# A change to a kernel

A Trainium2 kernel in raw Bass. Each change is traced through the code before it is run; then its result is given, and at the end why.

## The inputs

The reference program's inputs, by name, type and shape:

~~~text
x: float32 [4, 512, 256]
ctx_1024: float32 [4, 512, 256]
mask_1x1xSxS2_ik0: int32 [1, 1, 512, 512]
L0_xattn_Wq: float32 [256, 256]
L0_xattn_bq: float32 [256]
L0_xattn_Wk: float32 [256, 256]
L0_xattn_bk: float32 [256]
L0_xattn_Wv: float32 [256, 256]
L0_xattn_bv: float32 [256]
L0_xattn_Er: float32 [512, 16]
L0_ffn_router_w: float32 [8, 256]
L0_ffn_w1: float32 [8, 1024, 256]
L0_ffn_b1: float32 [8, 1024]
L0_ffn_w2: float32 [8, 256, 1024]
L0_ffn_b2: float32 [8, 256]
L1_xattn_w_q: float32 [256, 256]
L1_xattn_w_k: float32 [256, 256]
L1_xattn_w_v: float32 [256, 256]
L1_xattn_w_o: float32 [256, 256]
L1_ffn_w_gate: float32 [1024, 256]
L1_ffn_w_up: float32 [1024, 256]
L1_ffn_w_down: float32 [256, 1024]
~~~

## The kernel

This version passes the check below. Parts that the changes do not touch are left out, as marked.

~~~python
from contextlib import ExitStack
import concourse.bass as bass
from concourse import mybir
ALU = mybir.AluOpType
ACT = mybir.ActivationFunctionType
AX = mybir.AxisListType
F32 = mybir.dt.float32
BF16 = mybir.dt.bfloat16
I32 = mybir.dt.int32
U32 = mybir.dt.uint32
P = 128
B, S, D = 4, 512, 256
TOK = B * S
TT = TOK // P
DK = D // P
HEADS, DH = 16, 16
NBH = B * HEADS
# ... lines 18 to 23 stand in the diff
PIECES = 6
KP = PIECES * DH
RING = 4
GROUP = 4
ROUND = 2 * GROUP
VW = DH + 1
CG = 32
# ... lines 31 to 33 left out
def wait(eng, sem, value):
    if isinstance(value, int) and value <= 0:
        return
    eng.wait_ge(sem, value)
def build(nc, a, out):
    top = ExitStack()
    def dram(name, shape, dt):
# ... lines 41 to 46 stand in the diff
            return nc.alloc_semaphore(name)
        def sb(ctx, name, shape, dt=F32):
            return ctx.enter_context(nc.sbuf_tensor(name, shape, dt))
        def banks(ctx, name, n, dt=F32):
            return [ctx.enter_context(nc.psum_tensor(f"{name}{i}", [P, 512], dt)) for i in range(n)]
        x = sb(top, "x", [P, TT, D])
        xn = sb(top, "xn", [P, TT, D])
        xnT = sb(top, "xnT", [P, DK, TOK])
# ... lines 55 to 60 stand in the diff
                mv = sb(ctx, f"mv{tag}", [P, TT, 2])
                ve = sb(ctx, f"ve{tag}", [P, TT])
                sd = sb(ctx, f"sd{tag}", [P, TT])
                rs = sb(ctx, f"rs{tag}", [P, TT])
                t1 = sb(ctx, f"t1{tag}", [P, TT])
                t2 = sb(ctx, f"t2{tag}", [P, TT])
                ps = banks(ctx, f"lnps{tag}", 4)
                s_stat, s_var, s_sd, s_rs = (sem(f"s_{n}{tag}") for n in ("stat", "var", "sd", "rs"))
                s_xn, s_tr, s_ev = (sem(f"s_{n}{tag}") for n in ("xn", "tr", "ev"))
                block = ctx.enter_context(nc.Block())
                @block.vector
                def _(dve):
# ... lines 73 to 81 left out
                    nc.vector.tensor_scalar(ve[:, :], mv[:, :, 1], LN_EPS, None, ALU.add).then_inc(s_var, 1)
                    dve.wait_ge(s_sd, 1)
                    nc.vector.reciprocal(rs[:, :], sd[:, :]).then_inc(s_rs, 1)
                    dve.wait_ge(s_rs, 1)
                    nc.vector.tensor_tensor(t1[:, :], rs[:, :], rs[:, :], ALU.mult).then_inc(s_rs, 1)
# ... lines 87 to 97 left out
                def _(act):
                    act.wait_ge(s_var, 2)
                    nc.scalar.activation(sd[:, :], ve[:, :], ACT.Sqrt).then_inc(s_sd, 1)
                    for u in range(B * DK):
                        c, dk = divmod(u, DK)
                        act.wait_ge(s_tr, u + 1)
                        nc.scalar.copy(xnT[:, dk, c * S:(c + 1) * S], ps[u % 4][:, :]).then_inc(s_ev, 1)
                @block.tensor
                def _(pe):
                    if load_x:
                        pe.wait_ge(s_const, 32)
                    for u in range(B * DK):
                        c, dk = divmod(u, DK)
                        pe.wait_ge(s_xn, NI * (c + 1))
                        wait(pe, s_ev, u - 3)
                        for j in range(NI):
                            tr = nc.tensor.transpose(ps[u % 4][:, j * P:(j + 1) * P],
                                                     xn[:, c * NI + j, dk * P:(dk + 1) * P], ident[:, :])
                        tr.then_inc(s_tr, 1)
        def project(tag, w_q, w_k, w_v, b_q, b_k, b_v, V, ctxT):
            with ExitStack() as ctx:
# ... lines 119 to 126 left out
                s_w, s_mm, s_full, s_r1, s_p2, s_p3 = (sem(f"s_{n}{tag}") for n in ("w", "mm", "full", "r1", "p2", "p3"))
# ... lines 128 to 170 left out
                def _(act):
                    act.wait_ge(s_w, 16 * loads)
                    for g, (qk, c, eh) in enumerate(units):
                        act.wait_ge(s_mm, g + 1)
                        wait(act, s_p3, g - 1)
                        if g >= 2:
                            act.wait_ge(s_out[g % 2], STORES * (g // 2))
                        if b_q is not None:
                            bias = bqk[:, qk, eh:eh + 1]
                            nc.scalar.activation(full[:, g % 2, :], ps[g % 4][:, :], ACT.Identity, bias=bias)
                            nc.scalar.activation(pieces[:, g % 2, 0, :], ps[g % 4][:, :], ACT.Identity,
                                                 bias=bias).then_inc(s_full, 1)
                        else:
                            nc.scalar.copy(full[:, g % 2, :], ps[g % 4][:, :])
                            nc.scalar.copy(pieces[:, g % 2, 0, :], ps[g % 4][:, :]).then_inc(s_full, 1)
# ... lines 186 to 412 left out
                def _(pool):
                    pool.wait_ge(vals.s_zero, 3)
                    def step(n, r, it):
                        if r % GROUP == 0 and (h := group_of(n, r, it, 0)):
                            vals.spread_values(pool, *h)
                    run_heads(pool, 0, NBH - 1, step)
# ... lines 419 to 442 left out
        def masked_attention(mask_bias, maskT, identb):
# ... lines 444 to 446 left out
            with ExitStack() as ctx:
# ... lines 448 to 458 left out
                psM = ctx.enter_context(nc.psum_tensor("mpsM", [P, 1024], BF16))
# ... lines 460 to 465 left out
                def _(sp):
                    def step(n, r, it):
                        if h := stage_of(n, r, it, LOAD):
                            m, slot, turn = h
                            wait(sp, s_bmm, NI * (m - RING + 1))
                            load_head(sp, m, qk[slot][0:KP, :], s_qk[slot])
                    run_heads(sp, -LOAD, last, step)
                @block.tensor
                def _(pe):
                    pe.wait_ge(s_one, RING)
                    def step(n, r, it):
# ... lines 477 to 481 left out
                        for i in range(NI):
# ... lines 483 to 494 left out
                            if rows and i == 1:
# ... lines 496 to 498 left out
                                for k in range(NI):
                                    tr = nc.tensor.transpose(psM[KP:KP + 3, k * P:(k + 1) * P], mp[:, slot, k, 0:3], identb[:, :])
# ... lines 501 to 509 left out
                def _(pool):
                    pool.wait_ge(s_one, RING + 1)
                    pool.wait_ge(vals.s_zero, 3)
                    def step(n, r, it):
                        if r % GROUP == 0 and (h := group_of(n, r, it, 0)):
                            vals.spread_values(pool, *h)
                        if h := stage_of(n, r, it, SOFT):
                            m, slot, turn = h
# ... lines 518 to 532 left out
                def _(dve):
# ... lines 534 to 537 left out
                    def step(n, r, it):
                        if h := stage_of(n, r, it, SOFT):
                            m, slot, turn = h
                            wait(dve, s_soft, NI * m)
                            for i in range(NI):
                                dve.wait_ge(s_smm, NI * m + i + 1)
                                dve.sem_inc(s_seen, 1)
                                nc.vector.tensor_tensor_reduce(
                                    out=unused[:, i, :], in0=psS[i % 2][:, :], in1=mask_bias[:, i, :], scale=1.0, scalar=-3.0e38,
                                    op0=ALU.add, op1=ALU.max, accum_out=mx[:, slot, i:i + 1]).then_inc(s_soft, 1)
                        if r % GROUP == 2 and (h := group_of(n, r, it, 2)):
                            vals.divide(dve, *h)
                    run_heads(dve, -LOAD, last, step)
                @block.scalar
                def _(act):
                    def step(n, r, it):
# ... lines 554 to 556 left out
                        if late and r % GROUP == 0:
                            g, par = group_of(n, r, it, 0)
                            wait(act, vals.s_pv, NI * (g - 1))
                        for j in range(NI):
                            if late:
                                m, slot, turn = late
                                act.wait_ge(s_bmm, NI * m + j + 1)
                                nc.scalar.activation(PT[r][:, j, :], psB[j % 2][:, :], ACT.Exp, scale=1.0 / 4).then_inc(s_exp, 1)
                            if rows and j == 2:
                                m, slot, turn = rows
                                act.wait_ge(s_mt, m + 1)
                                nc.scalar.copy(qk[slot][KP:KM, 0:S], psM[KP:KM, 0:S]).then_inc(s_row, 1)
# ... lines 569 to 574 stand in the diff
            attn = xn[:, :, :].rearrange("p t d -> p (t d)").rearrange("p (m i d) -> p m i d", i=NI, d=DH)
            with ExitStack() as c0:
                ErP = sb(c0, "ErP", [KP, S], BF16)
                with ExitStack() as c1:
                    er = sb(c1, "er", [KP, S])
                    ep = sb(c1, "ep", [KP, 2, S])
                    eb = sb(c1, "eb", [KP, 3, S], BF16)
                    above = sb(c1, "above", [P, P])
                    s_er, s_above, s_cc, s_es, s_pick = (sem(f"s_{n}") for n in ("er", "above", "cc", "es", "pick"))
                    block = c1.enter_context(nc.Block())
                    @block.sync
                    def _(sp):
                        sp.dma_start(x[:, :, :], a["x"].rearrange("b (i p) d -> p (b i) d", p=P)).then_inc(s_const, 16)
                        sp.dma_start(ident[:, :], a["ident"]).then_inc(s_const, 16)
                        sp.dma_start(ctxT[:, :, :], a["ctxT"].rearrange("(k p) t -> p k t", p=P)).then_inc(s_ctx, 16)
# ... lines 590 to 595 stand in the diff
                            sp.dma_start(ErP[rows, :], eb[rows, piece, :]).then_inc(s_pick, 16)
# ... lines 597 to 602 stand in the diff
                        dve.wait_ge(s_const, 32)
                        nc.vector.tensor_copy(identb[:, :], ident[:, :]).then_inc(s_cc, 1)
                        dve.wait_ge(s_er, 16)
                        nc.vector.tensor_copy(eb[:, 0, :], er[:, :]).then_inc(s_es, 1)
                        dve.wait_ge(s_es, 1)
                        nc.vector.tensor_tensor(ep[:, 0, :], er[:, :], eb[:, 0, :], ALU.subtract).then_inc(s_es, 1)
# ... lines 609 to 611 left out
                        nc.vector.tensor_tensor(ep[:, 1, :], ep[:, 0, :], eb[:, 1, :], ALU.subtract).then_inc(s_es, 1)
# ... lines 613 to 618 left out
            def add_attention():
                s_res = sem("s_res")
                with nc.Block() as block:
                    @block.vector
                    def _(dve):
                        for b in range(B):
                            to = x[:, b * NI:(b + 1) * NI, :].rearrange("p i (h d) -> p i h d", d=DH)
                            src = attn[:, b * HEADS:(b + 1) * HEADS, :, :].rearrange("p h i d -> p i h d")
                            for i in range(NI):
                                nc.vector.tensor_tensor(to[:, i], to[:, i], src[:, i], ALU.add).then_inc(s_res, 1)
# ... lines 629 to 635 stand in the diff
                mask_bias = sb(c2, "mask_bias", [P, NI, S])
                maskT = sb(c2, "maskT", [P, NI, S], BF16)
                with ExitStack() as c3:
                    mask = sb(c3, "mask", [P, 2, NI, S], I32)
                    s_mask, s_mb = sem("s_mask"), sem("s_mb")
                    block = c3.enter_context(nc.Block())
                    @block.sync
                    def _(sp):
                        for n, name in enumerate(("mask", "maskT")):
                            sp.dma_start(mask[:, n, :, :], a[name].rearrange("a b (i p) s -> p (a b i) s", p=P)).then_inc(s_mask, 16)
                    @block.vector
                    def _(dve):
                        dve.wait_ge(s_mask, 32)
                        for n, to in enumerate((mask_bias, maskT)):
                            nc.vector.tensor_scalar(to[:, :, :], mask[:, n, :, :], 0.0, NEG, ALU.is_equal, ALU.mult).then_inc(s_mb, 1)
                masked_attention(mask_bias, maskT, identb)
            out_projection(nc, a, sem, sb, banks, x, attn, ident)
        layer_norm("d")
        ffn(nc, a, sem, sb, banks, x, xn, ident, out)
def out_projection(nc, a, sem, sb, banks, x, attn, ident):
    with ExitStack() as ctx:
        w = sb(ctx, "wo", [P, DK, D])
        aN = sb(ctx, "aN", [P, TT, D])
        aT = sb(ctx, "aT", [P, DK, TOK])
        pt = banks(ctx, "opt", 4)
        po = banks(ctx, "opo", 4)
        s_w, s_n, s_tr, s_ev, s_mm, s_x = (sem(f"s_op{n}") for n in ("w", "n", "tr", "ev", "mm", "x"))
        block = ctx.enter_context(nc.Block())
        @block.sync
        def _(sp):
            sp.dma_start(w[:, :, :], a["L1_WoT"].rearrange("(k p) e -> p k e", p=P)).then_inc(s_w, 16)
        @block.vector
        def _(dve):
            for t in range(TT):
                b, i = divmod(t, NI)
                nc.vector.tensor_copy(aN[:, t, :].rearrange("p (h d) -> p h d", d=DH),
                                      attn[:, b * HEADS:(b + 1) * HEADS, i, :]).then_inc(s_n, 1)
            for t in range(TT):
                dve.wait_ge(s_mm, t + 1)
                nc.vector.tensor_tensor(x[:, t, :], po[t % 4][:, 0:D], x[:, t, :], ALU.add).then_inc(s_x, 1)
        @block.tensor
        def _(pe):
            pe.wait_ge(s_w, 16)
            for c in range(B):
                for dk in range(DK):
                    u = c * DK + dk
                    pe.wait_ge(s_n, NI * (c + 1))
                    wait(pe, s_ev, u - 3)
                    for j in range(NI):
                        tr = nc.tensor.transpose(pt[u % 4][:, j * P:(j + 1) * P], aN[:, c * NI + j, dk * P:(dk + 1) * P], ident[:, :])
                    tr.then_inc(s_tr, 1)
                pe.wait_ge(s_ev, DK * (c + 1))
                for j in range(NI):
                    t = c * NI + j
                    wait(pe, s_x, t - 3)
                    for dk in range(DK):
                        mm = nc.tensor.matmul(po[t % 4][:, 0:D], aT[:, dk, t * P:(t + 1) * P], w[:, dk, :],
                                              start=(dk == 0), stop=(dk == DK - 1))
                    mm.then_inc(s_mm, 1)
        @block.scalar
        def _(act):
            for u in range(B * DK):
# ... lines 698 to 845 stand in the diff
        ws = sb(ctx, "ws", [P, 3])
        identb = sb(ctx, "identb", [P, P], BF16)
        with ExitStack() as c1:
            w = [sb(c1, f"wf{n}", [P, 2 * F]) for n in range(3)]
            r1 = sb(c1, "wr1", [P, 2 * F])
            r2 = sb(c1, "wr2", [P, 2 * F])
            asum = sb(c1, "asum", [P, 3])
            scale = sb(c1, "wscale", [P, 3])
            ones = sb(c1, "onesPP", [P, P])
            pm = banks(c1, "pm", 1)[0]
            s_w = [sem(f"s_fw{n}") for n in range(3)]
            s_one, s_sum, s_mm, s_sc, s_q = (sem(f"s_f{n}") for n in ("one", "sum", "mm", "sc", "q"))
            block = c1.enter_context(nc.Block())
            @block.sync
            def _(sp):
                for n, name in enumerate(("gateT", "upT", "downT")):
                    free = F if n < 2 else D
                    sp.dma_start(w[n][:, :].rearrange("p (k f) -> p k f", f=free),
                                 a[name].rearrange("(k p) f -> p k f", p=P)).then_inc(s_w[n], 16)
            @block.tensor
            def _(pe):
                pe.wait_ge(s_one, 1)
                pe.wait_ge(s_sum, 3)
                nc.tensor.matmul(pm[:, 0:3], ones[:, :], asum[:, :], start=True, stop=True).then_inc(s_mm, 1)
# ... lines 870 to 895 left out
        ys = sb(ctx, "ys", [P, TT])
# ... lines 897 to 911 left out
        ptx = [ctx.enter_context(nc.psum_tensor(f"ptx{i}", [P, F], BF16)) for i in range(2)]
        py = banks(ctx, "pfy", 2)
        s_a, s_s, s_r, s_xq, s_tr, s_ev = (sem(f"s_g{n}") for n in ("a", "s", "r", "xq", "tr", "ev"))
        s_g, s_u, s_si, s_h, s_ha, s_hs, s_hr, s_hq, s_ht, s_he, s_y, s_o = (
            sem(f"s_h{n}") for n in ("g", "u", "si", "h", "ha", "hs", "hr", "hq", "ht", "he", "y", "o"))
        s_st = [sem(f"s_st{i}") for i in range(2)]
        block = ctx.enter_context(nc.Block())
# ... lines 919 to 970 left out
        def _(sp):
            for t in range(TT):
                sp.wait_ge(s_o, t + 1)
                sp.dma_start(out_v[t], y[t % 2][:, :]).then_inc(s_st[t % 2], 16)
            for i in range(2):
                sp.wait_ge(s_st[i], 16 * TT // 2)
        @block.tensor
        def _(pe):
            for c in range(B):
                pe.wait_ge(s_xq, NI * (c + 1))
                wait(pe, s_ev, c - 1)
                for dk in range(DK):
                    for j in range(NI):
                        tr = nc.tensor.transpose(ptx[c % 2][:, (dk * NI + j) * P:(dk * NI + j + 1) * P],
                                                 xq[:, c * NI + j, dk * P:(dk + 1) * P], identb[:, :])
                tr.then_inc(s_tr, 1)
            def gate_up(t):
# ... lines 988 to 990 left out
                for n in range(2):
                    wait(pe, s_si, 2 * (t - 1) + n + 1)
                    for dk in range(DK):
                        mm = nc.tensor.matmul(pg[n][:, :], xqT[:, dk, t * P:(t + 1) * P], gq[:, dk, n * 512:(n + 1) * 512],
# ... lines 995 to 997 left out
                    for dk in range(DK):
                        mm = nc.tensor.matmul(pu[n][:, :], xqT[:, dk, t * P:(t + 1) * P], uq[:, dk, n * 512:(n + 1) * 512],
# ... lines 1000 to 1002 left out
            for t in range(TT):
# ... lines 1004 to 1008 left out
                for f in range(FB):
                    tr = nc.tensor.transpose(ptx[i][:, f * P:(f + 1) * P], hq[i][:, f * P:(f + 1) * P], identb[:, :])
# ... lines 1011 to 1013 left out
                for f in range(FB):
                    mm = nc.tensor.matmul(py[i][:, 0:D], hqT[i][:, f * P:(f + 1) * P], dq[:, f, :],
                                          start=(f == 0), stop=(f == FB - 1))
                mm.then_inc(s_y, 1)
        @block.scalar
        def _(act):
            for c in range(B):
                act.wait_ge(s_tr, c + 1)
                nc.scalar.copy(xqT[:, :, c * S:(c + 1) * S], ptx[c % 2][:, :].rearrange("p (k s) -> p k s", s=S)).then_inc(s_ev, 1)
            act.wait_ge(s_s, 3)
            def hidden_out(t):
                act.wait_ge(s_ht, t + 1)
                wait(act, s_y, t - 1)
                nc.scalar.copy(hqT[t % 2][:, :], ptx[t % 2][:, :]).then_inc(s_he, 1)
            for t in range(TT):
                wait(act, s_h, 2 * (t - 1))
                for n in range(2):
                    act.wait_ge(s_g, 2 * t + n + 1)
# ... lines 1032 to 1036 left out
def kernel(**inputs):
    import numpy as np
    import concourse.bacc as bacc
    from concourse.bass_utils import run_bass_kernel_spmd
# ... lines 1041 to 1046 stand in the diff
        "mask": g["mask_1x1xSxS2_ik0"], "maskT": t(g["mask_1x1xSxS2_ik0"]),
        "above": np.triu(np.ones((P, P), np.float32), 1),
        "ident": np.eye(P, dtype=np.float32),
        "iota": np.ascontiguousarray(np.broadcast_to(np.arange(E, dtype=np.float32), (P, E))),
        "L0_WqT": t(g["L0_xattn_Wq"]), "L0_WkT": t(g["L0_xattn_Wk"]), "L0_WvT": t(g["L0_xattn_Wv"]),
# ... lines 1052 to 1058 stand in the diff
    }
    nc = bacc.Bacc("TRN2", target_bir_lowering=False, num_devices=1)
    aps = {n: nc.dram_tensor(f"in_{n}", v.shape, mybir.dt.from_np(v.dtype), kind="ExternalInput").ap()
           for n, v in arrays.items()}
    out = nc.dram_tensor("out", (B, S, D), F32, kind="ExternalOutput").ap()
# ... lines 1064 to 1066 left out
~~~

## The check

Each version is built for the chip and then run in the instruction-level simulator with its race detector on. The run must end, and the outputs must be finite and agree with the reference within bounds. A version can fail by a data race, a semaphore race, a deadlock, NaN or inf, wrong values, a read of memory that it has not written, or a refusal by the build. The simulator fills memory that was never written with NaN and refuses most reads of bytes that still belong to an earlier tile. The race detector takes semaphore waits and drains, with what follows from them, as order. Queue order serves between TensorE's matmuls and transposes, except in the row-tile case below; on another engine it does not order a compute instruction's write after an earlier compute instruction's read, whatever the distance. It also counts as data races, when nothing orders them, two engines on one PSUM bank and 32-partition quadrant, reads included; two matmuls from different row tiles of one tiling mode into one bank and quadrant; and two Pool instructions in which different Q7 cores both read or both write the same 16 partitions, the cores being counted from each operand's start partition. A wait on an engine's compute instruction covers its earlier compute instructions. Most reads of SBUF or PSUM bytes last written under another tensor's name are refused, padding included.

## Change 1, to the kernel above

~~~diff
--- before.py
+++ after.py
@@ -18,6 +18,8 @@
 NI = S // P
 E, F, TOPK = 8, 1024, 2
 FB = F // P
+SLOT_TILES = (TOK * TOPK + E * (P - 1)) // P
+W1_ROW = DK * F + FB
 NEG = -2.0 ** 100
 LN_EPS = 1e-5
 MAGIC = 1.5 * 2.0 ** 23
@@ -41,6 +43,8 @@
         return nc.dram_tensor(name, shape, dt)
     packed = dram("packed", (PIECES, B, D, 2, S), BF16)
     REL_W = sum(w for unit in CAUSAL_UNITS for _, _, w in unit)
+    slots_in = dram("slots_in", (SLOT_TILES * P, D), F32)
+    slots_out = dram("slots_out", (SLOT_TILES * P, D), F32)
     rel = [dram(f"rel_{r}", (P, REL_W), F32) for r in range(RING)]
     with top:
         def sem(name):
@@ -55,6 +59,7 @@
         ident = sb(top, "ident", [P, P])
         s_const = sem("s_const")
         s_ctx = sem("s_ctx")
+        s_zeroed = sem("s_zeroed")
         def layer_norm(tag, load_x=False):
             with ExitStack() as ctx:
                 stats = sb(ctx, f"stats{tag}", [P, TT, 6])
@@ -569,6 +574,7 @@
                     run_heads(act, -LOAD, last, step)
         with ExitStack() as ctx:
             ctxT = sb(ctx, "ctxT", [P, DK, TOK])
+            zero_row = sb(ctx, "zero_row", [P, D])
             V = sb(ctx, "V", [P, NBH, NI, VW])
             identb = sb(ctx, "identb0", [P, P], BF16)
             dmask = sb(ctx, "dmask", [P, P], BF16)
@@ -590,6 +596,9 @@
                         er_t = a["ErT"].tensor
                         sp.dma_start(er[:, :], bass.AP(er_t, 0, [[0, PIECES], [S, DH], [1, S]])).then_inc(s_er, 16)
                         sp.dma_start(above[:, :], a["above"]).then_inc(s_above, 16)
+                        sp.wait_ge(s_cc, 1)
+                        sp.dma_start(slots_in[:, :].rearrange("(n p) d -> p n d", p=P),
+                                     zero_row[:, :].unsqueeze(1).broadcast_to([P, SLOT_TILES, D])).then_inc(s_zeroed, 16)
                         sp.wait_ge(s_es, 5)
                         for g, piece in enumerate(LK):
                             rows = slice(g * DH, (g + 1) * DH)
@@ -597,6 +606,7 @@
                         sp.wait_ge(s_pick, 16 * PIECES)
                     @block.vector
                     def _(dve):
+                        nc.vector.memset(zero_row[:, :], 0.0).then_inc(s_cc, 1)
                         nc.vector.memset(V[:, :, :, DH:VW], 1.0).then_inc(s_cc, 1)
                         dve.wait_ge(s_above, 16)
                         nc.vector.tensor_scalar(dmask[:, :], above[:, :], NEG, None, ALU.mult).then_inc(s_cc, 1)
@@ -629,7 +639,7 @@
             with nc.cleanup_on_exit():
                 add_attention()
                 layer_norm("b")
-                moe(nc, a, sem, sb, banks, x, xnT, ident)
+                moe(nc, a, sem, sb, banks, x, xn, xnT, ident, slots_in, slots_out, s_zeroed)
             layer_norm("c")
             project("c", a["L1_WqT"], a["L1_WkT"], a["L1_WvT"], None, None, None, V, ctxT)
             with ExitStack() as c2:
@@ -698,148 +708,298 @@
                 c, dk = divmod(u, DK)
                 act.wait_ge(s_tr, u + 1)
                 nc.scalar.copy(aT[:, dk, c * S:(c + 1) * S], pt[u % 4][:, :]).then_inc(s_ev, 1)
-def moe(nc, a, sem, sb, banks, x, xnT, ident):
+def moe(nc, a, sem, sb, banks, x, xn, xnT, ident, slots_in, slots_out, s_zeroed):
     with ExitStack() as ctx:
-        wtok = sb(ctx, "wtok", [P, TT, E])
-        with ExitStack() as c1:
-            rw = sb(c1, "rw", [P, DK, E])
-            iota = sb(c1, "iota", [P, E])
-            lg = sb(c1, "lg", [P, TT, E])
-            best = sb(c1, "best", [P, TT, 8])
-            bidx = sb(c1, "bidx", [P, TT, 8], U32)
-            idx = sb(c1, "idx", [P, TT, 8])
-            d12 = sb(c1, "d12", [P, TT])
-            e12 = sb(c1, "e12", [P, TT])
-            p1 = sb(c1, "p1", [P, TT])
-            p2 = sb(c1, "p2", [P, TT])
-            den = sb(c1, "den", [P, TT])
-            oh = sb(c1, "oh", [P, 2, TT, E])
-            pl = banks(c1, "pl", 1)[0]
-            s_w, s_mm, s_lg, s_b, s_i, s_d, s_e, s_p, s_oh = (sem(f"s_ro{n}") for n in ("w", "mm", "lg", "b", "i", "d", "e", "p", "oh"))
-            block = c1.enter_context(nc.Block())
-            @block.sync
-            def _(sp):
-                sp.dma_start(rw[:, :, :], a["routerT"].rearrange("(k p) e -> p k e", p=P)).then_inc(s_w, 16)
-                sp.dma_start(iota[:, :], a["iota"]).then_inc(s_w, 16)
-            @block.tensor
-            def _(pe):
-                pe.wait_ge(s_w, 32)
-                for t in range(TT):
-                    for dk in range(DK):
-                        mm = nc.tensor.matmul(pl[:, t * E:(t + 1) * E], xnT[:, dk, t * P:(t + 1) * P], rw[:, dk, :],
-                                              start=(dk == 0), stop=(dk == DK - 1))
-                mm.then_inc(s_mm, 1)
-            @block.scalar
-            def _(act):
-                act.wait_ge(s_d, 1)
-                nc.scalar.activation(e12[:, :], d12[:, :], ACT.Exp).then_inc(s_e, 1)
-            @block.vector
-            def _(dve):
-                dve.wait_ge(s_mm, 1)
-                nc.vector.tensor_copy(lg[:, :, :].rearrange("p t e -> p (t e)"), pl[:, 0:TT * E]).then_inc(s_lg, 1)
-                dve.wait_ge(s_lg, 1)
-                for t in range(TT):
-                    nc.vector.max(best[:, t, :], lg[:, t, :]).then_inc(s_b, 1)
-                for t in range(TT):
-                    dve.wait_ge(s_b, t + 1)
-                    last = nc.vector.max_index(bidx[:, t, :], best[:, t, :], lg[:, t, :])
-                last.then_inc(s_i, 1)
-                nc.vector.tensor_tensor(d12[:, :], best[:, :, 1], best[:, :, 0], ALU.subtract).then_inc(s_d, 1)
-                dve.wait_ge(s_i, 1)
-                nc.vector.tensor_copy(idx[:, :, :], bidx[:, :, :]).then_inc(s_i, 1)
-                dve.wait_ge(s_e, 1)
-                nc.vector.tensor_scalar(den[:, :], e12[:, :], 1.0, None, ALU.add).then_inc(s_p, 1)
-                dve.wait_ge(s_p, 1)
-                nc.vector.reciprocal(p1[:, :], den[:, :]).then_inc(s_p, 1)
-                dve.wait_ge(s_p, 2)
-                nc.vector.tensor_tensor(p2[:, :], e12[:, :], p1[:, :], ALU.mult).then_inc(s_p, 1)
-                dve.wait_ge(s_i, 2)
-                dve.wait_ge(s_w, 32)
-                for n in range(2):
-                    nc.vector.tensor_tensor(oh[:, n, :, :], iota[:, :].unsqueeze(1).broadcast_to([P, TT, E]),
-                                            idx[:, :, n:n + 1].broadcast_to([P, TT, E]), ALU.is_equal).then_inc(s_oh, 1)
-                dve.wait_ge(s_p, 3)
-                for n, p in enumerate((p1, p2)):
-                    dve.wait_ge(s_oh, n + 1)
-                    nc.vector.tensor_tensor(oh[:, n, :, :], oh[:, n, :, :], p[:, :].unsqueeze(2).broadcast_to([P, TT, E]),
-                                            ALU.mult).then_inc(s_oh, 1)
-                dve.wait_ge(s_oh, 4)
-                nc.vector.tensor_tensor(wtok[:, :, :], oh[:, 0, :, :], oh[:, 1, :, :], ALU.add).then_inc(s_oh, 1)
-        w1 = [sb(ctx, f"w1_{i}", [P, DK, F]) for i in range(2)]
-        w2 = [sb(ctx, f"w2_{i}", [P, FB, D]) for i in range(2)]
-        b1 = [sb(ctx, f"b1_{i}", [P, FB]) for i in range(2)]
-        b2 = [sb(ctx, f"b2_{i}", [1, D]) for i in range(2)]
-        ones = sb(ctx, "ones1", [1, P])
-        hT = [sb(ctx, f"hT{i}", [P, FB, S]) for i in range(2)]
-        ph = banks(ctx, "ph", 4)
-        py = banks(ctx, "py", 2)
-        s_w = [sem(f"s_moew{i}") for i in range(2)]
-        s_h, s_g, s_y, s_x, s_one = (sem(f"s_moe{n}") for n in ("h", "g", "y", "x", "one"))
-        NS = 2 * B
-        block = ctx.enter_context(nc.Block())
-        def run(eng, step):
-            for s in range(NS):
-                step(s, s, 0)
-            with eng.Fori(1, E // 2) as it:
-                for s in range(NS):
-                    step(it * NS + s, s, it)
+        prob = sb(ctx, "prob", [P, TOPK, TT])
+        slot_of = sb(ctx, "slot_of", [P, TOPK * TT], U32)
+        expert_of = sb(ctx, "expert_of", [P, SLOT_TILES], I32)
+        with ExitStack() as c2:
+            w2 = sb(c2, "w2", [P, E, FB * D])
+            s_w2 = sem("s_moew2")
+            s_scattered = sem("s_scattered")
+            route(nc, a, sem, sb, banks, xn, xnT, prob, slot_of, expert_of, w2, s_w2, slots_in, s_zeroed, s_scattered)
+            experts(nc, a, sem, sb, banks, ident, expert_of, w2, s_w2, slots_in, slots_out, s_scattered)
+        combine(nc, sem, sb, x, prob, slot_of, slots_out)
+def route(nc, a, sem, sb, banks, xn, xnT, prob, slot_of, expert_of, w2, s_w2, slots_in, s_zeroed, s_scattered):
+    C = TT * E
+    with ExitStack() as c1:
+        rw = sb(c1, "rw", [P, DK, E])
+        iota = sb(c1, "iota", [P, E])
+        tile_no = sb(c1, "tile_no", [P, SLOT_TILES])
+        before = sb(c1, "before", [P, P])
+        prior = sb(c1, "prior", [P, TOPK, TOPK * C])
+        same = sb(c1, "same", [P, E])
+        ones = sb(c1, "onesr", [P, P])
+        lg = sb(c1, "lg", [P, TT, E])
+        best = sb(c1, "best", [P, TT, 8])
+        bidx = sb(c1, "bidx", [P, TT, 8], U32)
+        idx = sb(c1, "idx", [P, TT, 8])
+        d12 = sb(c1, "d12", [P, TT])
+        e12 = sb(c1, "e12", [P, TT])
+        den = sb(c1, "den", [P, TT])
+        chosen = sb(c1, "chosen", [P, TOPK, C])
+        totals = sb(c1, "totals", [P, TOPK, P])
+        place = sb(c1, "place", [P, TOPK * C])
+        picked = sb(c1, "picked", [P, TOPK * C])
+        slot = sb(c1, "slot", [P, TOPK * TT])
+        frac = sb(c1, "frac", [P, E])
+        whole = sb(c1, "whole", [P, E])
+        tiles = sb(c1, "tiles", [P, E])
+        ends = sb(c1, "ends", [P, E + 1])
+        past = sb(c1, "past", [P, SLOT_TILES, E])
+        past_n = sb(c1, "past_n", [P, SLOT_TILES])
+        expert = sb(c1, "expert", [P, SLOT_TILES])
+        pl = banks(c1, "pl", 1)[0]
+        pt = banks(c1, "ptot", 1)[0]
+        pr = banks(c1, "prank", 1)[0]
+        pc = banks(c1, "pcount", 1)[0]
+        s_w, s_k, s_mm, s_lg, s_b, s_i, s_d, s_e, s_p, s_oh, s_tot, s_totc, s_rank, s_cnt, s_one, s_place, s_slot = (
+            sem(f"s_ro{n}") for n in ("w", "k", "mm", "lg", "b", "i", "d", "e", "p", "oh", "tot", "totc", "rank",
+                                      "cnt", "one", "place", "slot"))
+        block = c1.enter_context(nc.Block())
         @block.sync
         def _(sp):
-            def load(e, i, s):
-                wait(sp, s_y, s)
-                sp.dma_start(w1[i][:, :, :], a["w1T"][bass.ds(e, 1), :, :].rearrange("a (k p) f -> p (a k) f", p=P)).then_inc(s_w[i], 16)
-                sp.dma_start(w2[i][:, :, :], a["w2T"][bass.ds(e, 1), :, :].rearrange("a (k p) d -> p (a k) d", p=P)).then_inc(s_w[i], 16)
-                sp.dma_start(b1[i][:, :], a["b1"][bass.ds(e, 1), :, :].rearrange("a p k -> p (a k)")).then_inc(s_w[i], 16)
-                sp.dma_start(b2[i][:, :], a["b2"][bass.ds(e, 1), :]).then_inc(s_w[i], 16)
-            for e in range(2):
-                load(e, e, 0)
-            with sp.Fori(1, E // 2) as it:
-                for i in range(2):
-                    load(2 * it + i, i, 4 * B * (2 * it + i - 1))
+            sp.dma_start(rw[:, :, :], a["routerT"].rearrange("(k p) e -> p k e", p=P)).then_inc(s_w, 16)
+            for dst, name in ((iota, "iota"), (tile_no, "tile_no"), (before, "above"), (same, "same")):
+                sp.dma_start(dst[:, :], a[name]).then_inc(s_k, 16)
+            sp.dma_start(prior[:, :, :], a["prior"]).then_inc(s_k, 16)
+            for e in range(E):
+                sp.dma_start(w2[:, e, :], a["w2p"][e]).then_inc(s_w2, 16)
         @block.tensor
         def _(pe):
+            pe.wait_ge(s_w, 16)
+            for t in range(TT):
+                for dk in range(DK):
+                    mm = nc.tensor.matmul(pl[:, t * E:(t + 1) * E], xnT[:, dk, t * P:(t + 1) * P], rw[:, dk, :],
+                                          start=(dk == 0), stop=(dk == DK - 1))
+            mm.then_inc(s_mm, 1)
             pe.wait_ge(s_one, 1)
-            def step(n, s, it):
-                i, c = divmod(s, B)
-                if c == 0:
-                    pe.wait_ge(s_w[i], 64 * (it + 1))
-                for f in range(FB):
-                    wait(pe, s_g, n * FB + f - 3)
-                    for dk in range(DK):
-                        mm = nc.tensor.matmul(ph[f % 4][:, :], w1[i][:, dk, f * P:(f + 1) * P], xnT[:, dk, c * S:(c + 1) * S],
-                                              start=(dk == 0), stop=(dk == DK - 1))
-                    mm.then_inc(s_h, 1)
-                pe.wait_ge(s_g, (n + 1) * FB)
-                for j in range(NI):
-                    wait(pe, s_x, n * NI + j - 1)
-                    for f in range(FB):
-                        nc.tensor.matmul(py[j % 2][:, 0:D], hT[s % 2][:, f, j * P:(j + 1) * P], w2[i][:, f, :],
-                                         start=(f == 0), stop=False)
-                    nc.tensor.matmul(py[j % 2][:, 0:D], ones[:, :], b2[i][:, :], start=False, stop=True).then_inc(s_y, 1)
-            run(pe, step)
+            pe.wait_ge(s_oh, TOPK)
+            pe.wait_ge(s_k, 16 * 5)
+            for k in range(TOPK):
+                mm = nc.tensor.matmul(pt[:, k * P:(k + 1) * P], chosen[:, k, :], ones[:, :], start=True, stop=True)
+            mm.then_inc(s_tot, 1)
+            nc.tensor.matmul(pr[:, 0:TOPK * C], before[:, :], chosen[:, :, :].rearrange("p k c -> p (k c)"),
+                             start=True, stop=False)
+            pe.wait_ge(s_totc, 1)
+            for k in range(TOPK):
+                mm = nc.tensor.matmul(pc[:, 0:E], totals[:, k, :], same[:, :], start=(k == 0), stop=(k == TOPK - 1))
+            mm.then_inc(s_cnt, 1)
+            for k in range(TOPK):
+                mm = nc.tensor.matmul(pr[:, 0:TOPK * C], totals[:, k, :], prior[:, k, :], start=False, stop=(k == TOPK - 1))
+            mm.then_inc(s_rank, 1)
         @block.scalar
         def _(act):
-            def step(n, s, it):
-                i, c = divmod(s, B)
-                if c == 0:
-                    act.wait_ge(s_w[i], 64 * (it + 1))
-                wait(act, s_y, NI * (n - 1))
-                for f in range(FB):
-                    act.wait_ge(s_h, n * FB + f + 1)
-                    nc.scalar.activation(hT[s % 2][:, f, :], ph[f % 4][:, :], ACT.Gelu, bias=b1[i][:, f:f + 1]).then_inc(s_g, 1)
-            run(act, step)
+            act.wait_ge(s_d, 1)
+            nc.scalar.activation(e12[:, :], d12[:, :], ACT.Exp).then_inc(s_e, 1)
         @block.vector
         def _(dve):
             nc.vector.memset(ones[:, :], 1.0).then_inc(s_one, 1)
-            def step(n, s, it):
-                i, c = divmod(s, B)
-                for j in range(NI):
-                    t = c * NI + j
-                    dve.wait_ge(s_y, n * NI + j + 1)
-                    w = wtok[:, t, i:i + 1] if isinstance(it, int) else wtok[:, t, bass.ds(2 * it + i, 1)]
-                    nc.vector.scalar_tensor_tensor(out=x[:, t, :], in0=py[j % 2][:, 0:D], scalar=w, in1=x[:, t, :],
-                                                   op0=ALU.mult, op1=ALU.add).then_inc(s_x, 1)
-            run(dve, step)
+            nc.vector.memset(ends[:, 0:1], 0.0).then_inc(s_one, 1)
+            dve.wait_ge(s_mm, 1)
+            nc.vector.tensor_copy(lg[:, :, :].rearrange("p t e -> p (t e)"), pl[:, 0:TT * E]).then_inc(s_lg, 1)
+            dve.wait_ge(s_lg, 1)
+            for t in range(TT):
+                nc.vector.max(best[:, t, :], lg[:, t, :]).then_inc(s_b, 1)
+            for t in range(TT):
+                dve.wait_ge(s_b, t + 1)
+                last = nc.vector.max_index(bidx[:, t, :], best[:, t, :], lg[:, t, :])
+            last.then_inc(s_i, 1)
+            nc.vector.tensor_tensor(d12[:, :], best[:, :, 1], best[:, :, 0], ALU.subtract).then_inc(s_d, 1)
+            dve.wait_ge(s_i, 1)
+            nc.vector.tensor_copy(idx[:, :, :], bidx[:, :, :]).then_inc(s_i, 1)
+            dve.wait_ge(s_i, 2)
+            dve.wait_ge(s_k, 16 * 5)
+            for k in range(TOPK):
+                nc.vector.tensor_tensor(chosen[:, k, :].rearrange("p (t e) -> p t e", e=E),
+                                        iota[:, :].unsqueeze(1).broadcast_to([P, TT, E]),
+                                        idx[:, :, k:k + 1].broadcast_to([P, TT, E]), ALU.is_equal).then_inc(s_oh, 1)
+            dve.wait_ge(s_tot, 1)
+            nc.vector.tensor_copy(totals[:, :, :].rearrange("p k c -> p (k c)"), pt[:, 0:TOPK * P]).then_inc(s_totc, 1)
+            dve.wait_ge(s_e, 1)
+            nc.vector.tensor_scalar(den[:, :], e12[:, :], 1.0, None, ALU.add).then_inc(s_p, 1)
+            dve.wait_ge(s_p, 1)
+            nc.vector.reciprocal(prob[:, 0, :], den[:, :]).then_inc(s_p, 1)
+            dve.wait_ge(s_p, 2)
+            nc.vector.tensor_tensor(prob[:, 1, :], e12[:, :], prob[:, 0, :], ALU.mult).then_inc(s_p, 1)
+            dve.wait_ge(s_cnt, 1)
+            nc.vector.tensor_scalar(frac[:, :], pc[:, 0:E], 1.0 / P, (P - 1) / P - 0.5 + 0.5 / P,
+                                    ALU.mult, ALU.add).then_inc(s_place, 1)
+            dve.wait_ge(s_place, 1)
+            nc.vector.tensor_scalar(whole[:, :], frac[:, :], MAGIC, None, ALU.add).then_inc(s_place, 1)
+            dve.wait_ge(s_place, 2)
+            nc.vector.tensor_scalar(tiles[:, :], whole[:, :], MAGIC, None, ALU.subtract).then_inc(s_place, 1)
+            dve.wait_ge(s_place, 3)
+            dve.wait_ge(s_one, 2)
+            for e in range(E):
+                dve.wait_ge(s_place, 3 + e)
+                nc.vector.tensor_tensor(ends[:, e + 1:e + 2], ends[:, e:e + 1], tiles[:, e:e + 1], ALU.add).then_inc(s_place, 1)
+            dve.wait_ge(s_place, 3 + E)
+            dve.wait_ge(s_rank, 1)
+            nc.vector.scalar_tensor_tensor(out=place[:, :].rearrange("p (t e) -> p t e", e=E),
+                                           in0=ends[:, 0:E].unsqueeze(1).broadcast_to([P, TOPK * TT, E]), scalar=float(P),
+                                           in1=pr[:, 0:TOPK * C].rearrange("p (t e) -> p t e", e=E),
+                                           op0=ALU.mult, op1=ALU.add).then_inc(s_slot, 1)
+            dve.wait_ge(s_slot, 1)
+            nc.vector.tensor_tensor(picked[:, :], place[:, :], chosen[:, :, :].rearrange("p k c -> p (k c)"),
+                                    ALU.mult).then_inc(s_slot, 1)
+            dve.wait_ge(s_slot, 2)
+            nc.vector.tensor_reduce(slot[:, :], picked[:, :].rearrange("p (t e) -> p t e", e=E), AX.X, ALU.add).then_inc(s_slot, 1)
+            dve.wait_ge(s_slot, 3)
+            nc.vector.tensor_copy(slot_of[:, :], slot[:, :]).then_inc(s_slot, 1)
+            nc.vector.tensor_tensor(past[:, :, :], tile_no[:, :].unsqueeze(2).broadcast_to([P, SLOT_TILES, E]),
+                                    ends[:, 1:E + 1].unsqueeze(1).broadcast_to([P, SLOT_TILES, E]), ALU.is_ge).then_inc(s_slot, 1)
+            dve.wait_ge(s_slot, 5)
+            nc.vector.tensor_reduce(past_n[:, :], past[:, :, :], AX.X, ALU.add).then_inc(s_slot, 1)
+            dve.wait_ge(s_slot, 6)
+            nc.vector.tensor_scalar(expert[:, :], past_n[:, :], float(E - 1), None, ALU.min).then_inc(s_slot, 1)
+            dve.wait_ge(s_slot, 7)
+            nc.vector.tensor_copy(expert_of[:, :], expert[:, :]).then_inc(s_slot, 1)
+        @block.gpsimd
+        def _(pool):
+            pool.wait_ge(s_slot, 4)
+            pool.wait_ge(s_zeroed, 16)
+            for k in range(TOPK):
+                for t in range(TT):
+                    c = k * TT + t
+                    pool.indirect_dma_start(slots_in[:, :], bass.IndirectOffsetOnAxis(slot_of[:, c:c + 1], 0),
+                                            xn[:, t, :], None).then_inc(s_scattered, 16)
+def experts(nc, a, sem, sb, banks, ident, expert_of, w2, s_w2, slots_in, slots_out, s_scattered):
+    RING3 = 3
+    with ExitStack() as ctx:
+        w1 = [sb(ctx, f"w1_{i}", [P, W1_ROW]) for i in range(RING3)]
+        b2 = [sb(ctx, f"b2_{i}", [P, D]) for i in range(RING3)]
+        xs = [sb(ctx, f"xs{i}", [P, D]) for i in range(RING3)]
+        xT = [sb(ctx, f"xT{i}", [P, DK, P]) for i in range(RING3)]
+        hT = [sb(ctx, f"hT{i}", [P, FB, P]) for i in range(RING3)]
+        ys = [sb(ctx, f"ys{i}", [P, D]) for i in range(RING3)]
+        px = banks(ctx, "px", 1)[0]
+        ph = banks(ctx, "ph", 2)
+        py = banks(ctx, "py", 1)[0]
+        s_w1 = [sem(f"s_moew1{i}") for i in range(RING3)]
+        s_st = [sem(f"s_moest{i}") for i in range(RING3)]
+        s_xt, s_xc, s_h, s_g, s_y, s_ye = (sem(f"s_moe{n}") for n in ("xt", "xc", "h", "g", "y", "ye"))
+        HALF = FB // 2
+        LOADS = 3 * 16
+        block = ctx.enter_context(nc.Block())
+        def run(eng, first, last, step):
+            for n in range(first, RING3):
+                step(n, n % RING3, n // RING3)
+            rounds = SLOT_TILES // RING3 - 1
+            with eng.Fori(1, rounds) as it:
+                for r in range(RING3):
+                    step(it * RING3 + r, r, it)
+            for n in range(rounds * RING3, last + 1):
+                step(n, n % RING3, n // RING3)
+        def tile_at(n, r, it, ahead):
+            if isinstance(n, int) and not 0 <= n + ahead < SLOT_TILES:
+                return None
+            return n + ahead, (r + ahead) % RING3, it + (r + ahead) // RING3
+        def rows_of(n):
+            return bass.ds(n * P, P)
+        @block.sync
+        def _(sp):
+            sp.wait_ge(s_scattered, 16 * TOPK * TT)
+            def step(n, r, it):
+                if h := tile_at(n, r, it, 2):
+                    m, i, turn = h
+                    e = sp.value_load(expert_of[0:1, bass.ds(m, 1)], min_val=0, max_val=E - 1)
+                    wait(sp, s_g, 2 * (m - 2))
+                    sp.dma_start(w1[i][:, :], a["w1p"][bass.ds(e, 1), :, :].rearrange("a p w -> p (a w)")).then_inc(s_w1[i], 16)
+                    sp.dma_start(xs[i][:, :], slots_in[rows_of(m), :]).then_inc(s_w1[i], 16)
+                    wait(sp, s_ye, m - 2)
+                    sp.dma_start(b2[i][:, :], a["b2"][bass.ds(e, 1), :].broadcast_to([P, D])).then_inc(s_w1[i], 16)
+                if h := tile_at(n, r, it, -1):
+                    m, i, turn = h
+                    sp.wait_ge(s_ye, m + 1)
+                    sp.dma_start(slots_out[rows_of(m), :], ys[i][:, :]).then_inc(s_st[i], 16)
+            run(sp, -2, SLOT_TILES, step)
+            for i in range(RING3):
+                sp.wait_ge(s_st[i], 16 * (SLOT_TILES // RING3))
+        @block.tensor
+        def _(pe):
+            pe.wait_ge(s_w2, 16 * E)
+            def step(n, r, it):
+                if h := tile_at(n, r, it, 1):
+                    m, i, turn = h
+                    pe.wait_ge(s_w1[i], LOADS * (turn + 1))
+                    wait(pe, s_xc, m)
+                    for dk in range(DK):
+                        tr = nc.tensor.transpose(px[:, dk * P:(dk + 1) * P], xs[i][:, dk * P:(dk + 1) * P], ident[:, :])
+                    tr.then_inc(s_xt, 1)
+                if h := tile_at(n, r, it, 0):
+                    m, i, turn = h
+                    pe.wait_ge(s_xc, m + 1)
+                    for half in range(2):
+                        wait(pe, s_g, 2 * (m - 1) + half + 1)
+                        for q in range(HALF):
+                            f = half * HALF + q
+                            for dk in range(DK):
+                                mm = nc.tensor.matmul(ph[half][:, q * P:(q + 1) * P],
+                                                      w1[i][:, dk * F + f * P:dk * F + (f + 1) * P], xT[i][:, dk, :],
+                                                      start=(dk == 0), stop=(dk == DK - 1))
+                        mm.then_inc(s_h, 1)
+                if h := tile_at(n, r, it, -1):
+                    m, i, turn = h
+                    e = pe.value_load(expert_of[0:1, bass.ds(m, 1)], min_val=0, max_val=E - 1)
+                    pe.wait_ge(s_g, 2 * (m + 1))
+                    wait(pe, s_ye, m)
+                    for f in range(FB):
+                        mm = nc.tensor.matmul(py[:, 0:D], hT[i][:, f, :],
+                                              w2[:, bass.ds(e, 1), f * D:(f + 1) * D].rearrange("p a d -> p (a d)"),
+                                              start=(f == 0), stop=(f == FB - 1))
+                    mm.then_inc(s_y, 1)
+            run(pe, -1, SLOT_TILES, step)
+        @block.scalar
+        def _(act):
+            def step(n, r, it):
+                if h := tile_at(n, r, it, 0):
+                    m, i, turn = h
+                    wait(act, s_y, m - 2)
+                    for half in range(2):
+                        act.wait_ge(s_h, 2 * m + half + 1)
+                        for q in range(HALF):
+                            f = half * HALF + q
+                            g = nc.scalar.activation(hT[i][:, f, :], ph[half][:, q * P:(q + 1) * P], ACT.Gelu,
+                                                     bias=w1[i][:, DK * F + f:DK * F + f + 1])
+                        g.then_inc(s_g, 1)
+            run(act, 0, SLOT_TILES - 1, step)
+        @block.vector
+        def _(dve):
+            def step(n, r, it):
+                if h := tile_at(n, r, it, 1):
+                    m, i, turn = h
+                    dve.wait_ge(s_xt, m + 1)
+                    wait(dve, s_h, 2 * (m - 2))
+                    nc.vector.tensor_copy(xT[i][:, :, :].rearrange("p k t -> p (k t)"), px[:, 0:D]).then_inc(s_xc, 1)
+                if h := tile_at(n, r, it, -1):
+                    m, i, turn = h
+                    dve.wait_ge(s_y, m + 1)
+                    if not isinstance(m, int) or m >= RING3:
+                        dve.wait_ge(s_st[i], 16 * turn)
+                    nc.vector.tensor_tensor(ys[i][:, :], py[:, 0:D], b2[i][:, :], ALU.add).then_inc(s_ye, 1)
+            run(dve, -1, SLOT_TILES, step)
+def combine(nc, sem, sb, x, prob, slot_of, slots_out):
+    with ExitStack() as ctx:
+        got = sb(ctx, "got", [P, TT, TOPK, D])
+        s_got = [sem(f"s_got{i}") for i in range(TT)]
+        s_x = sem("s_combined")
+        block = ctx.enter_context(nc.Block())
+        @block.gpsimd
+        def _(pool):
+            for t in range(TT):
+                for k in range(TOPK):
+                    c = k * TT + t
+                    pool.indirect_dma_start(got[:, t, k, :], None, slots_out[:, :],
+                                            bass.IndirectOffsetOnAxis(slot_of[:, c:c + 1], 0)).then_inc(s_got[t], 16)
+        @block.vector
+        def _(dve):
+            for t in range(TT):
+                dve.wait_ge(s_got[t], 16 * TOPK)
+                for k in range(TOPK):
+                    wait(dve, s_x, TOPK * t + k)
+                    nc.vector.scalar_tensor_tensor(out=x[:, t, :], in0=got[:, t, k, :], scalar=prob[:, k, t:t + 1],
+                                                   in1=x[:, t, :], op0=ALU.mult, op1=ALU.add).then_inc(s_x, 1)
 def ffn(nc, a, sem, sb, banks, x, xn, ident, out):
     with ExitStack() as ctx:
         wq = [sb(ctx, f"wq{n}", [P, 2 * F], BF16) for n in range(3)]
@@ -1041,6 +1201,7 @@
     g = {n: np.asarray(v) for n, v in inputs.items()}
     t = lambda v: np.ascontiguousarray(np.swapaxes(v, -1, -2))
     cols = lambda v: np.ascontiguousarray(np.swapaxes(v.reshape(*v.shape[:-1], -1, P), -1, -2))
+    by_partition = lambda v: np.ascontiguousarray(np.swapaxes(v.reshape(E, -1, P, v.shape[-1]), 1, 2).reshape(E, P, -1))
     arrays = {
         "x": g["x"],
         "ctxT": t(g["ctx_1024"].reshape(TOK, D)),
@@ -1052,7 +1213,12 @@
         "L0_bq": cols(g["L0_xattn_bq"]), "L0_bk": cols(g["L0_xattn_bk"]), "L0_bv": g["L0_xattn_bv"],
         "ErT": t(g["L0_xattn_Er"]),
         "routerT": t(g["L0_ffn_router_w"]),
-        "w1T": t(g["L0_ffn_w1"]), "w2T": t(g["L0_ffn_w2"]), "b1": cols(g["L0_ffn_b1"]), "b2": g["L0_ffn_b2"],
+        "w1p": np.ascontiguousarray(np.concatenate([by_partition(t(g["L0_ffn_w1"])), cols(g["L0_ffn_b1"])], axis=-1)),
+        "w2p": by_partition(t(g["L0_ffn_w2"])), "b2": g["L0_ffn_b2"],
+        "tile_no": np.ascontiguousarray(np.broadcast_to(np.arange(SLOT_TILES, dtype=np.float32), (P, SLOT_TILES))),
+        "same": np.tile(np.eye(E, dtype=np.float32), (TT, 1)),
+        "prior": np.ascontiguousarray(np.kron(np.triu(np.ones((TOPK * TT,) * 2, np.float32), 1), np.eye(E, dtype=np.float32))
+                                      .reshape(TOPK, P, TOPK * P).swapaxes(0, 1)),
         "L1_WqT": t(g["L1_xattn_w_q"]), "L1_WkT": t(g["L1_xattn_w_k"]), "L1_WvT": t(g["L1_xattn_w_v"]),
         "L1_WoT": t(g["L1_xattn_w_o"]),
         "gateT": t(g["L1_ffn_w_gate"]), "upT": t(g["L1_ffn_w_up"]), "downT": t(g["L1_ffn_w_down"]),
~~~

### Trace

1. Hunks in order.
 - Constants: `SLOT_TILES = (4096 + 8*127)//128 = 39`, `W1_ROW = 2*1024 + 8 = 2056`.
 - DRAM tensors `slots_in` and `slots_out`, each [4992, 256] F32. Semaphore `s_zeroed`. SBUF `zero_row`.
 - Setup block: a DVE memset of `zero_row` with an `s_cc` increment, an SP wait on `s_cc`, and a DMA that zeroes `slots_in`.
 - The `moe` call and body become `route`, `experts` and `combine`: four PSUM banks in each of the first two, indirect DMAs on Pool, register loads on SP and PE.
 - Host arrays `w1p`, `w2p`, `tile_no`, `same`, `prior`.

2. Setup. The memset of `zero_row` is DVE's first instruction, so `sp.wait_ge(s_cc, 1)` can only be met after it; every printed increment of `s_cc` is on DVE. SP issues `er` and `above` before that wait, so no cycle forms. Could an unseen wait on `s_cc` now be one too weak? Lines 609 to 611 and 613 to 618 are left out; no printed line waits on it. The zeroing DMA is awaited by `pool.wait_ge(s_zeroed, 16)` before any scatter, and `zero_row` lives in the outer `ctx`, past that point.

3. SBUF during `experts`, in bytes per partition. Outer: x, xn, xnT, ctxT 4*16384 = 65536; V 64*4*17*4 = 17408; ident 512; zero_row 1024; identb0 and dmask 512; sum 84992. prob, slot_of, expert_of add 412. w2 is 8*2048*4 = 65536. w1 3*8224 = 24672, hT 12288, the four others 3072 each = 12288; sum 49248. Total 200188. The Trainium skill's SBUF page gives about 208 KiB usable, 212992, so about 12 KiB is spare. `ErP` is scoped to `c0`, which closes before. The attention phases gain 1024; their totals cannot be formed.

4. Routing arithmetic. `pt` holds `chosen[:, k, :].T @ ones`: row (t, e) has the count, repeated over 128 columns. `before` is `above`, ones where column exceeds row, so `pr[m]` first counts chosen tokens on partitions below m. `prior` is kron(triu of 32, eye 8) reshaped to [128, 2, 256]; it adds the counts of all earlier (k, t) with the same e. `pc` sums by expert through `same`, [128, 8]. All shapes agree: 256 columns in `pr`, 8 in `pc`.

5. Rounding. The added constant is 0.49609375. A count of 128 gives 1.496, rounded to 1; 129 gives 1.5039, rounded to 2; 0 gives 0; so it is a ceiling. `ends` starts at the memset 0 and accumulates. Can the tiles exceed 39? The sum of ceilings is at most floor(5112/128) = 39. `past_n` counts ends not above the tile number, clipped to 7. Slots are unique over partitions, k and t, so one scatter never repeats a row, which the DMA page warns against.

6. PSUM in `route`. The `pr` group is open while the `pc` group runs, and `pc` uses `start=True`. The PSUM page says such a start clears its own bank and quadrants only; `pr` and `pc` are separate banks of [P, 512] F32, so `pr` keeps its bits. DVE reads `pt` after `s_tot` while PE writes `pr`: another bank. DVE reads `pc` after `s_cnt` and `pr` after `s_rank`, each following its last write. `place` has one PSUM input, `in1`, which is legal.

7. DVE dependencies in `route`. `picked` reads `chosen` with no direct `s_oh` wait; DVE passed `s_tot`, which PE raises only after `pe.wait_ge(s_oh, TOPK)`. `d12` reads `best` after the wait for `s_b` 16. `s_k` takes five DMAs and both waits are 80. `s_slot` runs 1 place, 2 picked, 3 slot, 4 slot_of, 5 past, 6 past_n, 7 expert, 8 expert_of; Pool's wait for 4 matches `slot_of`. No buffer is overwritten after a read on DVE.

8. Scatters. 32 DMAs leave together into `slots_in[:, :]`. Are these unordered writes of the same memory? The rows named by `slot_of` are disjoint by step 5; only a detector that took the whole output pattern would see overlap. Nothing printed says it does, so a residual doubt stays here. SP then waits for 512 = 16*32 on `s_scattered`. `xn` is the tokens normalised by `layer_norm("b")`, and `slot_of` outlives `route`.

9. `run` trips. SP starts at n = -2: r = 1, turn -1, ahead 2 gives tile 0, slot 0, turn 0. `Fori(1, 12)` covers n = 3 to 35, if the end is exclusive as the removed `Fori(1, E // 2)` implies. The tail runs 36 to 39. At n = 36 the load is tile 38; at 37 the index 39 returns None; at 39 the store is tile 38. In the loop r = 0, ahead -1 gives slot 2, turn it-1, so at it = 1 DVE waits for 0 on `s_st[2]`, met at once, right for tile 2's first use.

10. Ring reuse. Load of tile m waits `s_g` for 2*(m-2): gelu of tile m-3 is done, hence its matmuls and transposes. `b2` waits `s_ye` m-2. `xT` waits `s_h` 2*(m-2). `hT` waits `s_y` m-2. `ys` waits `s_st[i]` 16*turn. Each names tile m-3, the slot's former owner. Does DVE read `b2` unordered, with no wait on `s_w1`? PE waited 48*(turn+1), all three loads, before tile m, and DVE's `s_y` follows from it; the same chain covers ACT's bias in `w1`. The next load on that semaphore is issued only after PE passed, so increments cannot mix.

11. PSUM in `experts`. `px`: PE waits `s_xc` m, DVE waits `s_xt` m+1. `ph[half]`: PE waits 2*(m-1)+half+1 gelu halves, so ACT has left that bank. `py`: PE waits `s_ye` m, DVE waits `s_y` m+1. Groups inside `ph` run one after another, so a start clears only finished groups' bits.

12. Deadlock, middle trip n = 10. SP loads tile 12 after `s_g` 20 and `s_ye` 10, that is tile 9 finished. PE at n = 10 transposes tile 11, whose load SP made at n = 9 needing only tile 8, then matmuls tile 10, then closes tile 9. No cycle. At the ends, PE n = 38 has no tile to transpose and n = 39 closes tile 38; SP's final wait is 16*13 per slot, with 13 stores each.

13. Values. `w1p` gives [E, P, DK*F] plus eight bias columns at DK*F+f, matching the indices; `w2p` gives f*D blocks. The product is [token, D] and `b2` is broadcast over partitions. Padding rows are zeros, so all of `slots_out` is finite and written. Register-indexed `w2` is a matmul moving operand with e bounded to 0..7; the Trainium skill does not forbid a register-held address there.

14. `combine`. Gathers follow the final store waits and the block end. Each tile waits 32 on its own `s_got[t]`, and the in-place adds on `x` wait for `s_x` TOPK*t+k.

15. Weighing. No fault was established. The riskiest new access is the group of unordered indirect scatters into `slots_in`: disjoint by the ranks in `pr`, kept after the zeroing by `pool.wait_ge(s_zeroed, 16)` and before the reads by `sp.wait_ge(s_scattered, 16 * TOPK * TT)`. Lesser doubts are the total of semaphores, unseen waits on `s_cc`, and builder support for the register loads. The version is expected to pass.

Verdict before the run: it passes the check (chance of passing: 75 in 100).

### Result

The version passed the check.

## Why change 1 passed

A near version failed with a data race:

~~~text
RaceCondition: Single-core race (core 0)
WRITE(w1_0) without proper synchronization with prior op READ(w1_0) which is Activation instruction #516, but this WRITE is only synchronized with Activation instructions through #515. The current op is SDMA packets on HWDGE queue of SP (qSPDynamicHW) engines 0,1,2,3,4,5,6,7,8,9,10,11,12,13,14,15 (#281 on engine 0).
Prior Instruction I-4843 : ACT Activation wait:S[s_moeh]>=1 out=[dt.float32@hT0_set:[[1024, 128], [1, 128]]] in=[dt.float32@ph0_set:[[512, 128], [1, 128]], dt.float32@w1_0_set+2048:[[2056, 128], [1, 1]], 1, 0] func=ActivationFunctionType.Gelu 
[cut]
~~~

From that version to this one (the hunks that bear on the fault; 5 others are left out):

~~~diff
--- before.py
+++ after.py
@@ -905,5 +905,5 @@
                     m, i, turn = h
                     e = sp.value_load(expert_of[0:1, bass.ds(m, 1)], min_val=0, max_val=E - 1)
-                    wait(sp, s_hd, m - 2)
+                    wait(sp, s_g, 2 * (m - 2))
                     sp.dma_start(w1[i][:, :], a["w1p"][bass.ds(e, 1), :, :].rearrange("a p w -> p (a w)")).then_inc(s_w1[i], 16)
                     sp.dma_start(xs[i][:, :], slots_in[rows_of(m), :]).then_inc(s_w1[i], 16)
@@ -940,6 +940,4 @@
                                                       start=(dk == 0), stop=(dk == DK - 1))
                         mm.then_inc(s_h, 1)
-                    mm = nc.tensor.transpose(px[1][:, 0:P], xT[i][:, 0, :], ident[:, :])
-                    mm.then_inc(s_hd, 1)
                 if h := tile_at(n, r, it, -1):
                     m, i, turn = h
~~~

The easiest place to break is the reuse of a `w1` slot. `w1p` packs the bias columns behind the weights, so `w1[i]` has two readers: PE's matmuls and ACT's `bias=w1[i][:, DK * F + f:DK * F + f + 1]`. The reload must follow the later one, ACT.

`wait(sp, s_g, 2 * (m - 2))` does that. For tile 3, which refills `w1_0`, it asks for 2: the last gelu of each half of tile 0. The check states that a wait on a compute instruction covers its engine's earlier compute instructions, so all eight gelus are covered. Each gelu half waited on `s_h`, so tile 0's matmuls and earlier transposes are covered too.

The near version waited `wait(sp, s_hd, m - 2)`, raised by a PE transpose into `px[1]` placed after the matmuls. That proves PE has finished with the slot. PE's own `wait(pe, s_g, 2 * (m - 1) + half + 1)` reaches only the preceding tile's gelus, and for tile 0 it waits for nothing.

The message fits: the unprotected READ is the gelu with `out` in `hT0`, `wait:S[s_moeh]>=1` and the bias at `w1_0` offset 2048, which is tile 0, f = 0. Order reached only #515, while this gelu is #516. The WRITE is an SP-queue DMA, likely tile 3's `w1` load. The rule is the message's: the write needs an order after that read.

The trace in hindsight. The forecast was right. Step 10 decided it: "gelu of tile m-3 is done, hence its matmuls and transposes" is the order the near version lacked, and the step also noted "ACT's bias in `w1`".

Step 15 ranked the scatters as the riskiest access, while the near run points to the `w1` refill. The pass settles, for the checker, step 8's doubt about overlapping scatters, the possible unseen waits on `s_cc`, the semaphore total, and builder support for the register loads. Step 9 rested on a guess that the end of `Fori` is exclusive, drawn from the removed loop; the pass bears it out. Step 2 rested in part on left-out lines. Behaviour on a chip was not run.

To carry over. When a change packs a second operand, here a bias, into a ring buffer that one engine used to read, list every engine that reads the slot and check that the refill waits on the last reader's completion. A semaphore from the matmul engine does not cover the activations that follow it.
